# A change to a kernel

A Trainium2 kernel in raw Bass. Each change is traced through the code before it is run; then its result is given, and at the end why.

## The inputs

The reference program's inputs, by name, type and shape:

~~~text
x: float32 [32, 32, 128]
ctx_1024: float32 [32, 257, 128]
mask_BxSxS2_ik0: int32 [32, 32, 257]
mask_Bx1x1xS2_ik0: int32 [32, 1, 1, 257]
L0_xattn_Wq: float32 [128, 128]
L0_xattn_bq: float32 [128]
L0_xattn_Wk: float32 [128, 128]
L0_xattn_bk: float32 [128]
L0_xattn_Wv: float32 [128, 128]
L0_xattn_bv: float32 [128]
L0_xattn_Wo: float32 [128, 128]
L0_xattn_bo: float32 [128]
L0_attn_w_qkv: float32 [128, 384]
L0_attn_b_qkv: float32 [384]
L0_attn_w_proj: float32 [128, 128]
L0_attn_b_proj: float32 [128]
L0_ffn_ln_g: float32 [128]
L0_ffn_ln_b: float32 [128]
L0_ffn_abel_w: float32 [128, 128]
L0_ffn_abel_b: float32 [128]
L0_ffn_gate_w_moe: float32 [128, 8]
L0_ffn_gate_b_moe: float32 [8]
L0_ffn_w1: float32 [8, 128, 512]
L0_ffn_b1: float32 [8, 512]
L0_ffn_w2: float32 [8, 512, 128]
L0_ffn_b2: float32 [8, 128]
L0_ffn_gens: float32 [3, 128, 128]
L0_ffn_mix_w: float32 [256, 1]
L0_ffn_mix_b: float32 [1]
L1_xattn_Wq: float32 [128, 128]
L1_xattn_bq: float32 [128]
L1_xattn_Wk: float32 [128, 128]
L1_xattn_bk: float32 [128]
L1_xattn_Wv: float32 [128, 128]
L1_xattn_bv: float32 [128]
L1_xattn_Wo: float32 [128, 128]
L1_xattn_bo: float32 [128]
L1_attn_qK: float32 [128, 128]
L1_attn_qV: float32 [128, 128]
L1_attn_kK: float32 [128, 128]
L1_attn_kV: float32 [128, 128]
L1_attn_vK: float32 [128, 128]
L1_attn_vV: float32 [128, 128]
L1_attn_pK: float32 [128, 128]
L1_attn_pV: float32 [128, 128]
L1_attn_fK: float32 [512, 128]
L1_attn_fV: float32 [512, 128]
L1_ffn_router_w: float32 [8, 128]
L1_ffn_router_b: float32 [8]
L1_ffn_W: float32 [8, 128, 256]
L1_ffn_V: float32 [8, 128, 256]
L1_ffn_W_out: float32 [8, 256, 128]
~~~

## The kernel

This version passes the check below. Parts that the changes do not touch are left out, as marked.

~~~python
import concourse.bass as bass
from concourse import mybir
from contextlib import ExitStack
NB, NQ, NK, D = 32, 32, 257, 128
TOKENS = NB * NQ
P = 128
TILES = TOKENS // P
BPT = P // NQ
GROUPS = 2
TPG = TILES // GROUPS
GW = TPG * P
H, HD = 16, D // 16
HG = 4
HPG = H // HG
KC = NK // P
LAST = KC * P
NE, DF, DH = 8, 4 * D, 256
# ... lines 18 to 21 left out
def perceiver(nc, io, out_d):
    fp32, fp32r, i32, u32 = mybir.dt.float32, mybir.dt.float32r, mybir.dt.int32, mybir.dt.uint32
    ALU, ACT, AX = mybir.AluOpType, mybir.ActivationFunctionType, mybir.AxisListType.X
    ctx = ExitStack()
    with ctx:
        def sb(name, shape, dt=fp32):
            return ctx.enter_context(nc.sbuf_tensor(name, shape, dt))
# ... lines 29 to 33 left out
        in_stages.update({
            "scores": {"b": TILES, "c": GROUPS, "f3": TILES, "f": GROUPS, "fp": GROUPS, "ff": TILES},
            "max": {"b": TILES, "f3": GROUPS, "fp": GROUPS, "ff": TILES},
            "exp": {"b": TILES, "c": GROUPS, "f3": GROUPS, "f": GROUPS, "fp": GROUPS, "ff": TILES},
            "pT": {"b": TILES, "c": TILES, "f3": 3 * GROUPS, "f": TILES, "fp": GROUPS, "ff": TILES},
# ... lines 39 to 45 stand in the diff
            "x_bias": {st: GROUPS for st in "bce"}, "obT": {st: GROUPS for st in "ce"}, "projected": {st: GROUPS for st in "ce"},
            "x": {st: GROUPS for st in "cdef"}, "x_res": {st: GROUPS for st in "df"},
            "wT_p": {"m": 1, "b": 1, "d": 1, "f": 2, "g": 1}, "wT": {"m": 1, "b": 1, "d": 1, "f": 2, "g": 1},
# ... lines 49 to 57 left out
        def sem(name):
            name = stage_of(name)[1]
            if name not in sems:
                sems[name] = ctx.enter_context(nc.semaphore(name))
            return sems[name]
        def nth(name, n):
            stage, rest = stage_of(name)
            if stage is not None:
                stages = list(in_stages[rest])
                n = n + sum(in_stages[rest][st] for st in stages[:stages.index(stage)])
            return sem(name), n
# ... lines 69 to 71 left out
        hT = sb("hT", [P, TOKENS])
        qT = sb("qT", [P, TOKENS])
        kT = sb("kT", [P, TOKENS])
        oT = sb("oT", [P, TOKENS])
        aT = sb("aT", [P, TOKENS])
        r1 = sb("r1", [P, NB * KC * D])
        ctxT = sb("ctxT", [P, NB, NK])
        r3 = sb("r3", [P, 4096])
        r4 = sb("r4", [P, 4096])
        parts = sb("parts", [P, 4096])
        r6 = sb("r6", [P, 4096])
        ctx_last = sb("ctx_last", [NB, D])
        ident = sb("ident", [P, P])
        ones = sb("ones", [P, P])
        blk = sb("blk", [P, HG, HPG])
        head_mask = sb("head_mask", [P, HPG])
# ... lines 88 to 93 stand in the diff
        var_eps = sb("var_eps", [P, 2, TILES])
        rstd = sb("rstd", [P, 2, TILES])
        minus_half = sb("minus_half", [P, 2 * TILES])
# ... lines 97 to 101 left out
        w_qkv = sb("w_qkv", [P, 3 * D])
# ... lines 103 to 110 left out
        head_max = sb("head_max", [P, GROUPS, HG, TPG * HPG])
        head_sum = sb("head_sum", [P, GROUPS, HG, TPG * HPG])
        head_inv = sb("head_inv", [P, GROUPS, HG, TPG * HPG])
# ... lines 114 to 138 left out
        top8 = sb("top8", [P, TILES, 8])
        top_index = sb("top_index", [P, TILES, 8], u32)
        top_f = sb("top_f", [P, TILES, 2])
# ... lines 142 to 148 stand in the diff
        e_group = sb("e_group", [4 * HG, HG])
        e_last_in = sb("e_last_in", [P, 2, BPT * HG])
        e_v_last = sb("e_v_last", [BPT * HG, 2, D])
# ... lines 152 to 166 left out
        def group_bank(g, k):
            return bank[4 * g + k]
        def gx(t, g):
            return t[:, g * TPG:(g + 1) * TPG, :] if len(t.shape) == 3 else t[:, g * GW:(g + 1) * GW]
# ... lines 171 to 194 left out
        def link(eng, key, ins):
            eng.wait_ge(sem("step_" + key), mark(key, ins))
        def k_heads(g):
            return (r4 if g == 0 else r1)[:, 0:TPG * 512].rearrange("p (j b n) -> p j b n", j=TPG, b=BPT)
        def v_heads(g):
# ... lines 200 to 205 stand in the diff
            return r6[:, g * 2048:(g + 1) * 2048].rearrange("p (j a n) -> p j a n", j=TPG, a=HG)
        def b_probs(t):
            return r3[:, t * NK:(t + 1) * NK]
        def b_probsT(t):
            return r6[:, 1536 + t * LAST:1536 + (t + 1) * LAST]
        b_last = r6[:, 0:TILES * NB].rearrange("p (t b) -> p t b", t=TILES)
        b_lastT = r6[0:NB, 512:512 + TILES * P].rearrange("p (t n) -> p t n", t=TILES)
# ... lines 213 to 217 left out
        e_mask = [r6[:, i * BPT * NK:(i + 1) * BPT * NK].bitcast(i32).rearrange("p (b k) -> p b k", b=BPT) for i in range(2)]
        e_ctx = ring(r6, 2 * BPT * NK, LAST)
        e_probs = [(r3[:, b * HG * NK:(b + 1) * HG * NK] if b < 3 else r4[:, 0:HG * NK]).rearrange("p (g k) -> p g k", g=HG)
                   for b in range(BPT)]
        e_v = ring(kT, 0, LAST).rearrange("p b (c d) -> p b c d", c=KC)
        e_probsT = [r4[:, HG * NK + i * KC * 512:HG * NK + (i + 1) * KC * 512].rearrange("p (c g n) -> p c g n", c=KC, g=HG) for i in range(2)]
        e_inv_tok = aT[:, 0:2 * P].rearrange("p (s n) -> p s n", s=2)
        e_scaled = h[:, 0:2, :].rearrange("p s (h q) -> p s h q", h=HPG)
        F0 = 5 * BPT * NK
        w_v = r1[:, F0:F0 + 4 * D].rearrange("p (i d) -> p i d", i=4)
# ... lines 228 to 231 left out
        before = r1[:, G0:G0 + P]
# ... lines 233 to 235 left out
        def patterns(g):
            return r3[:, g * 2048:g * 2048 + 1536].rearrange("p (j i n) -> p j i n", j=TPG, i=3)
        def p_probs(g):
            return r3[:, g * 2048:g * 2048 + 512].rearrange("p (j n) -> p j n", j=TPG)
# ... lines 240 to 244 left out
        moe = kT[:, :].rearrange("p (t d) -> p t d", t=TILES)
        moeT = aT
        mixed = h
        def hidden(slot):
            return (r3 if slot == 0 else r4)[:, :].rearrange("p (c n) -> p c n", c=4)
        def nonabel_p(g, half):
            return bank[6 * g + half][:, 0:2 * (D + 1)].rearrange("p (j n) -> p j n", j=2)
        def x_part(part):
            return parts[:, part * TOKENS:(part + 1) * TOKENS]
        def w1_part(slot, part):
            at = 2 * TOKENS + (2 * slot + part) * DF
            return parts[:, at:at + DF]
# ... lines 257 to 266 left out
        def _(sp):
# ... lines 268 to 274 left out
            sp.dma_start(bo_row[:, :], io["L0_xattn_bo"].rearrange("(a n) -> a n", a=1).broadcast_to([P, D])).then_inc(sem("b_w_loaded"), 16)
# ... lines 276 to 281 left out
            sp.dma_start(w_qkv[:, :], io["L0_attn_w_qkv"]).then_inc(sem("c_w_loaded"), 16)
# ... lines 283 to 285 left out
            sp.dma_start(bproj_row[:, :], io["L0_attn_b_proj"].rearrange("(a n) -> a n", a=1).broadcast_to([P, D])).then_inc(sem("c_w_loaded"), 16)
# ... lines 287 to 297 left out
            ):
                sp.dma_start(dst, src).then_inc(sem("d_w_loaded"), 16)
# ... lines 300 to 303 left out
            sp.dma_start(bo1_row[:, :], io["L1_xattn_bo"].rearrange("(a n) -> a n", a=1).broadcast_to([P, D])).then_inc(sem("e_w_loaded"), 16)
            for i, name in enumerate(("qK", "kK", "vK")):
                sp.dma_start(w_b[:, i, :], io["L1_attn_" + name]).then_inc(sem("f_w_loaded"), 16)
            sp.dma_start(router_row[:, :], io["L1_ffn_router_b"].rearrange("(a n) -> a n", a=1).broadcast_to([P, NE])).then_inc(sem("g_w_loaded"), 16)
            sp.wait_ge(sem("b_av"), TILES)
            sp.dma_start(router_rows[:, :], io["L1_ffn_router_w"]).then_inc(sem("g_w_loaded"), 16)
            for i, name in enumerate(("qV", "kV", "vV", "pV")):
                sp.dma_start(w_v[:, i, :], io["L1_attn_" + name]).then_inc(sem("f_w_loaded"), 16)
# ... lines 312 to 325 left out
            def load_mask(t, slot):
                src = io["mask_Bx1x1xS2_ik0"].rearrange("b a c k -> (a c) (b k)")[:, bass.ds(t * BPT * NK, BPT * NK)]
                sp.dma_start(r6[:, slot * BPT * NK:(slot + 1) * BPT * NK].bitcast(i32),
                             src.broadcast_to([P, BPT * NK])).then_inc(sem(f"e_mask_loaded{slot}"), 16)
# ... lines 330 to 360 left out
            mh = minus_half[:, 0:n * TPG].rearrange("p (n t) -> p n t", n=n)
            nc.gpsimd.tensor_tensor(rstd[:, 0:n, sl], var_eps[:, 0:n, sl], mh, ALU.pow).then_inc(sem(ph + "_rstd"), 1)
        def pool_add_row(gp, ph, g, row, loaded):
# ... lines 364 to 378 stand in the diff
                tile = src[:, g * GW + j * P:g * GW + (j + 1) * P].rearrange("p (b k) -> p b k", b=BPT)
                i = nc.scalar.activation(v_in(g)[:, j, :, :].rearrange("p b (h k) -> p b h k", h=HPG),
                                         tile.unsqueeze(2).broadcast_to([P, BPT, HPG, NQ]), ACT.Copy)
            i.then_inc(sem(ph + "_v_in"), 1)
        def pool_inv_tok(gp, ph, g):
            gp.wait_ge(*nth(ph + "_inv", g + 1))
            for j in range(TPG):
                dst = h[:, g * TPG + j, :].rearrange("p (a h d) -> p a h d", a=HG, h=HPG)
                i = nc.gpsimd.tensor_copy(dst, head_inv[:, g, :, j * HPG:(j + 1) * HPG].unsqueeze(3).broadcast_to([P, HG, HPG, HD]))
            i.then_inc(sem(ph + "_inv_tok"), 1)
        def pool_split_w1(gp, ph, e, slot):
            loads, ups = (16, 8) if ph == "d" else (32, 4)
            w, high, low = w1[:, slot, :], w1_part(slot, 0), w1_part(slot, 1)
            if not (isinstance(e, int) and e < 2):
                gp.wait_ge(*nth(ph + "_up", ups * (e - 1)))
            wait_alone(gp, ph + f"_w1_loaded{slot}", loads // 2 * (e - slot) + loads)
            nc.gpsimd.tensor_copy(high.bitcast(fp32r), w).then_inc(sem(ph + "_w1_high"), 1)
            gp.wait_ge(*nth(ph + "_w1_high", e + 1))
            nc.gpsimd.tensor_tensor(low.bitcast(fp32r), w, high, ALU.subtract).then_inc(sem(ph + "_w1_split"), 1)
        def pool_split_other_w1(gp, ph):
            with gp.Fori(1, NE // 2) as pair_of_experts:
                for slot in range(2):
                    pool_split_w1(gp, ph, 2 * pair_of_experts + slot, slot)
        @block.gpsimd
        def _(gp):
            nc.gpsimd.memset(minus_half[:, :], -0.5)
            nc.gpsimd.memset(ident[:, :], 0.0)
# ... lines 406 to 411 left out
            link(gp, "g", nc.gpsimd.memset(last_mask[:, :, :], 1.0))
            def keep(t, pattern, base, chan, fill, op=ALU.is_ge):
                link(gp, "g", nc.gpsimd.affine_select(out=t, in_=t, compare_op=op, fill=fill, base=base,
                                                      pattern=pattern, channel_multiplier=chan))
            keep(ident[:, :], [[-1, P]], 0, 1, 1.0, ALU.not_equal)
            keep(blk[:, :, :], [[-NQ, HG], [-HD, HPG]], 0, 1, 0.0)
            keep(blk[:, :, :], [[NQ, HG], [HD, HPG]], HD - 1, -1, 0.0)
            keep(v_mask[:, :, :, :], [[0, HG], [-NQ, HPG], [0, HD]], 0, 1, 0.0)
            keep(v_mask[:, :, :, :], [[0, HG], [NQ, HPG], [0, HD]], NQ - 1, -1, 0.0)
# ... lines 421 to 425 left out
            link(gp, "g", nc.gpsimd.iota(iota_i[:, :], pattern=[[1, NE]], base=0, channel_multiplier=0))
# ... lines 427 to 432 left out
            link(gp, "g", nc.gpsimd.memset(before[:, :], 1.0))
            nc.gpsimd.affine_select(out=before[:, :], in_=before[:, :], compare_op=ALU.is_ge, fill=0.0, base=-1,
                                    pattern=[[1, P]], channel_multiplier=-1).then_inc(sem("g_before"), 1)
            for g in range(GROUPS):
# ... lines 437 to 444 stand in the diff
                pool_rstd(gp, "d", g, 2)
            for g in range(GROUPS):
                gp.wait_ge(*nth("d_normed", g + 1))
                nc.gpsimd.tensor_tensor(gx(x, g), gx(x, g), gx(res, g), ALU.add).then_inc(sem("d_x_res"), 1)
            for g in range(GROUPS):
                gp.wait_ge(*nth("d_x_res", g + 1))
                gp.wait_ge(sem("d_abel"), g + 1)
                nc.gpsimd.tensor_tensor(gx(x, g), gx(x, g), gx(abel, g), ALU.add).then_inc(sem("d_x_abel"), 1)
            pool_split_other_w1(gp, "d")
            def prepare_keys(t, slot, b):
# ... lines 455 to 459 left out
                if b == 0:
                    nc.gpsimd.tensor_copy(e_last_in[:, slot, :].rearrange("p (b g) -> p b g", b=BPT),
                                          ctxT[:, bass.ds(BPT * t, BPT), LAST:NK].broadcast_to([P, BPT, HG]))
                nc.gpsimd.tensor_copy(e_ctx[:, b, :], ctxT[:, bass.ds(BPT * t + b, 1), 0:LAST].rearrange("p a k -> p (a k)")).then_inc(sem("e_prep"), 1)
            def prepare_queries(t, slot, b):
                nc.gpsimd.tensor_tensor(e_q[:, b, :].rearrange("p (h q) -> p h q", h=HPG),
                                        qT[:, bass.ds(t * P + b * NQ, NQ)].unsqueeze(1).broadcast_to([P, HPG, NQ]),
                                        head_mask[:, :].unsqueeze(2).broadcast_to([P, HPG, NQ]), ALU.mult).then_inc(sem("e_q"), 1)
            def pool_step(t, slot, b):
                gp.wait_ge(sem("e_exp"), BPT * t + (b + 1))
                nc.gpsimd.tensor_tensor(e_p_last[:, b, b * HG:(b + 1) * HG], e_probs[b][:, :, LAST:NK].rearrange("p g a -> p (g a)"),
                                        ones[:, 0:HG], ALU.mult).then_inc(sem("e_p_last"), 1)
                gp.wait_ge(sem("e_inv"), BPT * t + (b + 1))
                nc.gpsimd.tensor_tensor(e_inv_tok[:, b % 2, :].rearrange("p (g f) -> p g f", g=HG),
                                        e_inv[:, b * HG:(b + 1) * HG].unsqueeze(2).broadcast_to([P, HG, NQ]),
                                        v_mask[:, :, :, :].rearrange("p g h d -> p g (h d)"), ALU.mult).then_inc(sem("e_inv_tok"), 1)
# ... lines 476 to 483 left out
                prepare_queries(0, 0, b)
            for g in range(GROUPS):
                pool_add_row(gp, "e", g, bo1_row, ("e_w_loaded", 16 * 8))
# ... lines 487 to 492 stand in the diff
                pool_inv_tok(gp, "f", g)
            for g in range(GROUPS):
                pool_rstd(gp, "f2", g, 1)
            for g in range(GROUPS):
                gp.wait_ge(sem("f_x2"), g + 1)
                nc.gpsimd.tensor_tensor(gx(x, g), gx(x, g), gx(res, g), ALU.add).then_inc(sem("f_x_res"), 1)
# ... lines 499 to 501 left out
        def dve_layer_norm(v, ph, g, src, twice=False):
            t0 = g * TPG
            for j in range(t0, t0 + TPG):
                i = nc.vector.bn_stats(stats[:, j, :], src[:, j, :])
            link(v, "v", i)
            for j in range(t0, t0 + TPG):
                i = nc.vector.bn_aggr(mean_var[:, j, :], stats[:, j, :])
            link(v, "v", i)
            var = mean_var[:, t0:t0 + TPG, 1:2].rearrange("p t a -> p (t a)")
            i = nc.vector.tensor_scalar(var_eps[:, 0, t0:t0 + TPG], var, EPS, None, ALU.add)
            if twice:
                i = nc.vector.tensor_scalar(var_eps[:, 1, t0:t0 + TPG], var, 1.0 + EPS, EPS * EPS, ALU.mult, ALU.add)
            i.then_inc(sem(ph + "_var"), 1)
        def dve_normalise(v, ph, g, src, n=0, dst=h, done="_h"):
            t0 = g * TPG
            v.wait_ge(*nth(ph + "_rstd", g + 1))
            for j in range(t0, t0 + TPG):
                i = nc.vector.tensor_scalar(dst[:, j, :], src[:, j, :], mean_var[:, j, 0:1], rstd[:, n, j:j + 1],
                                            ALU.subtract, ALU.mult)
            i.then_inc(sem(ph + done), 1)
        def pe_transpose_group(pe, g, src, k, ready):
            for s, n in ready:
                pe.wait_ge(*nth(s, n))
# ... lines 525 to 542 stand in the diff
                pe.wait_ge(*nth(ph + "_shifted", HG * (g + 1)))
                for j in range(TPG):
                    for b in range(BPT):
                        i = nc.tensor.matmul(group_bank(g, j)[:, b * P:(b + 1) * P], v_in(g)[:, j, b, :], vw, start=True, stop=True)
                    i.then_inc(sem(ph + "_v"), 1)
            for g in range(GROUPS):
                pe.wait_ge(*nth(ph + "_v_heads", TPG * (g + 1)))
                pe.wait_ge(*nth(ph + "_exp", g + 1))
                for j in range(TPG):
                    for a in range(HG):
                        i = nc.tensor.transpose(group_bank(g, j)[:, a * P:(a + 1) * P], probs(g)[:, a, j, :], ident[:, :])
                    i.then_inc(sem(ph + "_pT"), 1)
            for g in range(GROUPS):
                for j in range(TPG):
                    pe.wait_ge(*nth(ph + "_probsT", g * TPG + TPG))
                    for b in range(BPT):
                        for a in range(HG):
                            at = j * P + b * NQ
                            i = nc.tensor.matmul(group_bank(g, 0)[a * NQ:(a + 1) * NQ, at:at + NQ],
                                                 v_heads(g)[:, j, b, a * NQ:(a + 1) * NQ],
                                                 probsT(g)[:, j, a, b * NQ:(b + 1) * NQ],
                                                 start=True, stop=True, tile_position=(0, a * NQ))
                pe.wait_ge(*nth(ph + "_inv_tok", g + 1))
# ... lines 566 to 582 stand in the diff
            for g in range(GROUPS):
                for j in range(TPG):
                    v.wait_ge(*nth(ph + "_v", g * TPG + j + 1))
                    nc.vector.tensor_tensor(v_heads(g)[:, j, :, :], group_bank(g, j)[:, :].rearrange("p (b n) -> p b n", b=BPT),
# ... lines 587 to 594 stand in the diff
                nc.vector.tensor_tensor(oT[:, g * GW:(g + 1) * GW], group_bank(g, 0)[:, :], aT[:, g * GW:(g + 1) * GW],
                                        ALU.mult).then_inc(sem(ph + "_oT"), 1)
        def act_self_attention(a_, ph, v_src, v_ready):
            for g in range(GROUPS):
                act_v_in(a_, ph, g, v_src, v_ready)
            for g in range(GROUPS):
# ... lines 601 to 604 left out
                i.then_inc(sem(ph + "_exp"), 1)
# ... lines 606 to 610 left out
            for g in range(GROUPS):
                a_.wait_ge(*nth(ph + "_out", g + 1))
                nc.scalar.activation(aT[:, g * GW:(g + 1) * GW], group_bank(g, 1)[:, :], ACT.Copy).then_inc(sem(ph + "_inv_rows"), 1)
# ... lines 614 to 620 left out
        def dve_top2(v, ph):
            for t in range(TILES):
                i = nc.vector.max(out=top8[:, t, :], in_=logits[:, t, :])
            link(v, "v", i)
# ... lines 625 to 629 left out
            link(v, "v", nc.vector.tensor_copy(top_f[:, :, :], top_index[:, :, 0:2]))
            for k in range(2):
                i = nc.vector.tensor_tensor(pick[:, k, :, :], iota8[:, :].unsqueeze(1).broadcast_to([P, TILES, NE]),
                                            top_f[:, :, k:k + 1].broadcast_to([P, TILES, NE]), ALU.is_equal)
            if ph == "g":
                link(v, "v", i)
                nc.vector.tensor_tensor(picked[:, :, :], pick[:, 0, :, :], pick[:, 1, :, :], ALU.add).then_inc(sem("g_picked_before"), 1)
                for t in range(1, TILES):
                    v.wait_ge(sem("g_picked_before"), t)
                    nc.vector.tensor_tensor(picked_before[:, t, :], picked_before[:, t - 1, :], picked[:, t - 1, :], ALU.add).then_inc(sem("g_picked_before"), 1)
            v.wait_ge(*nth(ph + "_top_tanh", 1))
            nc.vector.tensor_scalar(top_p[:, 0, :], top_p[:, 1, :], -0.5, 0.5, ALU.mult, ALU.add)
            link(v, "v", nc.vector.tensor_scalar(top_p[:, 2, :], top_p[:, 1, :], 0.5, 0.5, ALU.mult, ALU.add))
            for k in range(2):
                i = nc.vector.tensor_tensor(pick[:, k, :, :], pick[:, k, :, :], top_p[:, 2 * k, :].unsqueeze(2).broadcast_to([P, TILES, NE]), ALU.mult)
            link(v, "v", i)
        def dve_accumulate(v, ph, e, groups=range(GROUPS)):
# ... lines 647 to 656 left out
        def _(pe):
# ... lines 658 to 699 left out
            nc.tensor.transpose(bank[7][:, 0:NB], ctx_last[:, :], ident[0:NB, 0:NB]).then_inc(sem("ctx_last_p"), 1)
            for n in range(NB // 2):
# ... lines 702 to 705 left out
                for b in range(2):
                    for c in range(KC):
                        i = nc.tensor.transpose(bank[n % 4][:, (b * KC + c) * P:(b * KC + c + 1) * P], ctx_keys[:, 2 * n + b, c, :], ident[:, :])
# ... lines 709 to 712 left out
            for g in range(GROUPS):
                for j in range(TPG):
                    t = g * TPG + j
                    for b in range(BPT):
                        i = nc.tensor.matmul(group_bank(g, j)[b * NQ:(b + 1) * NQ, 0:NK], kT[:, t * P + b * NQ:t * P + (b + 1) * NQ],
                                             ctxT[:, BPT * t + b, :], start=True, stop=True, tile_position=(0, b * NQ))
                    i.then_inc(sem("b_scores"), 1)
            for t in range(TILES):
                pe.wait_ge(*nth("b_exp", t + 1))
                for c in range(KC):
                    nc.tensor.transpose(bank[t][:, c * P:(c + 1) * P], b_probs(t)[:, c * P:(c + 1) * P], ident[:, :])
                pe.wait_ge(sem("b_last"), t + 1)
                nc.tensor.transpose(bank[t][0:NB, KC * P:KC * P + P], b_last[:, t, :], ident[:, :]).then_inc(sem("b_pT"), 1)
            for t in range(TILES):
                pe.wait_ge(*nth("b_probsT", t + 1))
                nc.tensor.matmul(bank[t][:, 0:D], b_lastT[:, t, :], ctx_last[:, :], start=True, stop=False)
                for c in range(KC):
                    for b in range(BPT):
                        i = nc.tensor.matmul(bank[t][b * NQ:(b + 1) * NQ, 0:D], b_probsT(t)[:, c * P + b * NQ:c * P + (b + 1) * NQ],
                                             ctx_keys[:, BPT * t + b, c, :], start=False, stop=c == KC - 1,
                                             tile_position=(0, b * NQ))
# ... lines 734 to 739 left out
            for g in range(GROUPS):
                pe.wait_ge(sem("b_voT"), g + 1)
                for j in range(TPG):
                    t = g * TPG + j
                    i = nc.tensor.matmul(group_bank(g, 3)[:, j * P:(j + 1) * P], aT[:, t * P:(t + 1) * P], w_aT[:, 2, :], start=True, stop=True)
# ... lines 745 to 748 left out
            for g in range(GROUPS):
                pe.wait_ge(*nth("c_hT", g + 1))
                nc.tensor.matmul(group_bank(g, 1)[:, :], w_qkv[:, D:2 * D], gx(hT, g), start=True, stop=True).then_inc(sem("c_k_p"), 1)
# ... lines 752 to 758 stand in the diff
                    t = g * TPG + j
                    i = nc.tensor.matmul(group_bank(g, 2)[:, j * P:(j + 1) * P], oT[:, t * P:(t + 1) * P], w_proj[:, :], start=True, stop=True)
                i.then_inc(sem("c_projected"), 1)
# ... lines 762 to 764 left out
            nc.tensor.transpose(group_bank(1, 1)[:, 0:4 * NE], b1_rows[:, :], ident[0:4 * NE, 0:4 * NE]).then_inc(sem("d_wT_p"), 1)
# ... lines 766 to 872 left out
            def scores(t, slot, b):
# ... lines 874 to 877 left out
                for g in range(HG):
                    rows = slice(g * NQ, (g + 1) * NQ)
                    nc.tensor.matmul(bank[g][:, 0:NK], e_q[rows, b, :], e_k[rows, b, :], start=True, stop=True,
                                     tile_position=(g * NQ, 0)).then_inc(sem("e_scores"), 1)
            def transpose_probs(t, slot, b):
# ... lines 883 to 885 left out
                nc.tensor.transpose(bank[7][0:BPT * HG, 2 * P:3 * P], e_p_last[:, b, :], ident[:, :]).then_inc(sem("e_p_last_p"), 1)
# ... lines 887 to 893 left out
            def outputs(t, slot, b):
# ... lines 895 to 904 left out
                nc.tensor.transpose(bank[7][:, P:2 * P], e_inv_tok[:, b % 2, :], ident[:, :]).then_inc(sem("e_out"), 1)
# ... lines 906 to 934 left out
            for i_ in range(3):
                i = nc.tensor.transpose(bank[2][:, i_ * P:(i_ + 1) * P], w_b[:, i_, :], ident[:, :])
            i.then_inc(sem("f_wT_p"), 1)
            for i_ in range(4):
                i = nc.tensor.transpose(bank[3][:, i_ * P:(i_ + 1) * P], f_k[:, i_, :], ident[:, :])
# ... lines 940 to 949 left out
            for g in range(GROUPS):
                pe.wait_ge(sem("f_patterns"), g + 1)
                for k in range(3):
                    for j in range(TPG):
                        i = nc.tensor.transpose(group_bank(g, k)[:, j * P:(j + 1) * P], patterns(g)[:, j, k, :], ident[:, :])
                    i.then_inc(sem("f3_pT"), 1)
            for g in range(GROUPS):
                pe.wait_ge(sem("f_aqT"), g + 1)
                nc.tensor.matmul(group_bank(g, 3)[:, :], w_v[:, 0, :], gx(hT, g), start=True, stop=True).then_inc(sem("f_q_p"), 1)
                pe.wait_ge(sem("f_akT"), g + 1)
                nc.tensor.matmul(group_bank(g, 0)[:, :], w_v[:, 1, :], gx(aT, g), start=True, stop=True).then_inc(sem("f_k_p"), 1)
# ... lines 961 to 967 stand in the diff
                    t = g * TPG + j
                    i = nc.tensor.matmul(group_bank(g, 2)[:, j * P:(j + 1) * P], oT[:, t * P:(t + 1) * P], w_aT[:, 3, :], start=True, stop=True)
                i.then_inc(sem("fp_scores"), 1)
            for g in range(GROUPS):
                pe.wait_ge(*nth("fp_exp", g + 1))
                for j in range(TPG):
                    i = nc.tensor.transpose(group_bank(g, 3)[:, j * P:(j + 1) * P], p_probs(g)[:, j, :], ident[:, :])
                i.then_inc(sem("fp_pT"), 1)
            for g in range(GROUPS):
                pe.wait_ge(sem("f_ppT"), g + 1)
                for j in range(TPG):
                    t = g * TPG + j
                    i = nc.tensor.matmul(group_bank(g, 0)[:, j * P:(j + 1) * P], aT[:, t * P:(t + 1) * P], w_v[:, 3, :], start=True, stop=True)
# ... lines 981 to 988 left out
            for g in range(GROUPS):
                for j in range(TPG):
                    pe.wait_ge(*nth("ff_exp", g * TPG + j + 1))
                    for c in range(4):
                        i = nc.tensor.transpose(group_bank(g, j)[:, c * P:(c + 1) * P], f_probs(g)[:, j, c, :], ident[:, :])
# ... lines 994 to 1001 left out
            nc.tensor.transpose(bank[2][:, 0:NE], router_rows[:, :], ident[0:NE, 0:NE]).then_inc(sem("g_wT_p"), 1)
# ... lines 1003 to 1049 left out
        def _(a_):
            def out_of_bank(dst, src, wait, done, bias=None, scale=None):
# ... lines 1052 to 1210 left out
        def _(v):
            eye3 = ident[:, :].unsqueeze(1).broadcast_to([P, 3, D])
            bank3 = bank[4][:, 0:3 * P].rearrange("p (i n) -> p i n", i=3)
            def dve_expm_step(n):
                if n == 0:
                    v.wait_ge(sem("gen_loaded"), 16)
                    nc.vector.scalar_tensor_tensor(taylor[:, :, :], gen[:, :, :], 1.0 / (ORDER << SQUARINGS), eye3, ALU.mult, ALU.add).then_inc(sem("taylor"), 1)
                elif n < ORDER:
                    v.wait_ge(sem("taylor_p"), n)
                    nc.vector.scalar_tensor_tensor(taylor[:, :, :], bank3, 1.0 / ((ORDER - n) << SQUARINGS), eye3, ALU.mult, ALU.add).then_inc(sem("taylor"), 1)
# ... lines 1221 to 1228 left out
            link(v, "v", nc.vector.tensor_reduce(head_mask[:, :], blk[:, :, :].rearrange("p g h -> p h g"), AX, ALU.add))
            link(v, "v", nc.vector.tensor_reduce(causal[:, :], causal4[:, :, :].rearrange("p b k -> p k b"), AX, ALU.add))
            i = nc.vector.tensor_copy(iota8[:, :], iota_i[:, :])
            link(v, "v", nc.vector.tensor_reduce(e_group[:, :], e_group16[:, :, :].rearrange("p b g -> p g b"), AX, ALU.add))
# ... lines 1233 to 1248 left out
            link(v, "v", nc.vector.tensor_scalar(b_mask, b_mask.bitcast(i32), 0, NEG, ALU.is_equal, ALU.mult))
            masked_at, max_at = {}, {}
            for t in range(TILES + 2):
                if t < TILES:
                    v.wait_ge(*nth("b_scores", t + 1))
                    masked_at[t] = mark("v", nc.vector.scalar_tensor_tensor(b_probs(t), bank[t][:, 0:NK], q_bk[:, t:t + 1], b_mask[:, t, :], ALU.add, ALU.add))
                if 1 <= t <= TILES:
                    v.wait_ge(sem("step_v"), masked_at[t - 1])
                    max_at[t - 1] = mark("v", nc.vector.tensor_reduce(row_max[:, t - 1:t], b_probs(t - 1), AX, ALU.max))
                if t >= 2:
                    v.wait_ge(sem("step_v"), max_at[t - 2])
                    nc.vector.tensor_scalar(row_max[:, TILES + t - 2:TILES + t - 1], row_max[:, t - 2:t - 1], -D ** -0.5, None, ALU.mult).then_inc(sem("b_max"), 1)
            for t in range(TILES):
                v.wait_ge(*nth("b_exp", t + 1))
                nc.vector.tensor_scalar(b_last[:, t, :], last_mask[:, t, :], b_probs(t)[:, LAST:NK], None, ALU.mult).then_inc(sem("b_last"), 1)
# ... lines 1264 to 1267 left out
            for g in range(GROUPS):
                v.wait_ge(*nth("b_x_bias", g + 1))
                v.wait_ge(*nth("b_out", g + 1))
                link(v, "v", nc.vector.tensor_tensor(gx(x, g), gx(x, g), group_bank(g, 3)[:, :].rearrange("p (j n) -> p j n", j=TPG), ALU.add))
            for g in range(GROUPS):
# ... lines 1273 to 1279 stand in the diff
                nc.vector.tensor_tensor(gx(x, g), gx(x, g), group_bank(g, 2)[:, :].rearrange("p (j n) -> p j n", j=TPG), ALU.add).then_inc(sem("c_x"), 1)
            v.wait_ge(*nth("c_x", GROUPS))
            for g in range(GROUPS):
# ... lines 1283 to 1290 left out
            link(v, "v", nc.vector.tensor_tensor(logits[:, :, :], bank[7][:, 0:TILES * NE].rearrange("p (t e) -> p t e", t=TILES),
                                                 gate_row[:, :].unsqueeze(1).broadcast_to([P, TILES, NE]), ALU.add))
            dve_top2(v, "d")
            by_expert = w_token[:, :, :].rearrange("p e t -> p t e")
            nc.vector.tensor_tensor(by_expert, pick[:, 0, :, :], pick[:, 1, :, :], ALU.add).then_inc(sem("d_w_token"), 1)
            for g in range(GROUPS):
                v.wait_ge(sem("d_abel_p"), g + 1)
                nc.vector.tensor_tensor(gx(abel, g), bank[6 + g][:, :].rearrange("p (j n) -> p j n", j=TPG),
                                        abel_row[:, :].unsqueeze(1).broadcast_to([P, TPG, D]), ALU.add).then_inc(sem("d_abel_s"), 1)
            nc.vector.tensor_scalar(mix_half[:, :], mix_b[:, :], 0.5, None, ALU.mult)
            for g in range(GROUPS):
                v.wait_ge(*nth("d_down", g + 1))
                for j in range(TPG):
                    t = g * TPG + j
                    i = nc.vector.tensor_scalar(moe[:, t, :], bank[4 + g][:, j * P:(j + 1) * P], w_token[:, 0, t:t + 1], None, ALU.mult)
                i.then_inc(sem("d_acc"), 1)
            for g in range(GROUPS):
                v.wait_ge(sem("d_moe_b2"), g + 1)
                v.wait_ge(*nth("d_acc", g + 1))
                nc.vector.tensor_tensor(gx(moe, g), bank[6 + g][:, :].rearrange("p (j n) -> p j n", j=TPG), gx(moe, g), ALU.add).then_inc(sem("d_acc"), 1)
            v.wait_ge(sem("d_abel"), GROUPS)
            for t in range(TILES):
                i = nc.vector.tensor_tensor_reduce(out=mixed[:, t, :], in0=abel[:, t, :], in1=mix_row[:, :], scale=1.0, scalar=0.0,
                                                   op0=ALU.mult, op1=ALU.add, accum_out=mix_z[:, 0, t:t + 1])
            link(v, "v", i)
# ... lines 1316 to 1352 left out
            def keys_out(t, slot, b):
                v.wait_ge(sem("e_prep"), BPT * t + (b + 1))
                v.wait_ge(sem("e_k_p"), BPT * t + (b + 1))
                nc.vector.scalar_tensor_tensor(e_k[:, b, :], bank[4][:, 0:NK], cols[:, BK1:BK1 + 1], e_keep[:, b, :], ALU.add, ALU.mult).then_inc(sem("e_k"), 1)
                nc.vector.tensor_scalar(e_add[:, b, :], e_keep[:, b, :], 1.0, 10000.0 * HD ** 0.5, ALU.subtract, ALU.mult).then_inc(sem("e_add"), 1)
            def last_values_out(t, slot, b):
                if b == 0:
                    v.wait_ge(sem("e_v_last_p"), t + 1)
                    nc.vector.tensor_tensor(e_v_last[:, slot, :].rearrange("p (g f) -> p g f", g=HG),
                                            bank[7][0:BPT * HG, 3 * P:4 * P].rearrange("p (g f) -> p g f", g=HG),
                                            e_group[:, :].unsqueeze(2).broadcast_to([BPT * HG, HG, NQ]), ALU.mult).then_inc(sem("e_v_last"), 1)
            def masked(t, slot, b):
                for g in range(HG):
# ... lines 1366 to 1369 left out
                    i = nc.vector.tensor_tensor_reduce(out=e_probs[b][:, g, :], in0=bank[g][:, 0:NK], in1=e_add[:, b, :], scale=1.0,
                                                       scalar=-3e38, op0=ALU.add, op1=ALU.max, accum_out=e_max[:, n:n + 1])
                i.then_inc(sem("e_max"), 1)
                v.wait_ge(sem("e_max"), BPT * t + (b + 1))
                nc.vector.tensor_scalar(e_nmax[:, b * HG:(b + 1) * HG], e_max[:, b * HG:(b + 1) * HG], -HD ** -0.5, None, ALU.mult).then_inc(sem("e_masked"), 1)
            def dve_step(t, slot, b):
# ... lines 1376 to 1384 left out
                nc.vector.tensor_copy(e_scaled[:, 0, :, :], bank[7][:, P:2 * P].rearrange("p (h q) -> p h q", h=HPG)).then_inc(sem("e_scale"), 1)
                v.wait_ge(sem("e_scale"), BPT * t + (b + 1))
                nc.vector.tensor_tensor(e_scaled[:, 1, :, :], bank[7][:, 0:P].rearrange("p (h q) -> p h q", h=HPG), e_scaled[:, 0, :, :],
                                        ALU.mult).then_inc(sem("e_scaled"), 1)
                v.wait_ge(sem("e_scaled"), BPT * t + (b + 1))
                nc.vector.tensor_reduce(oT[:, bass.ds(t * P + b * NQ, NQ)], e_scaled[:, 1, :, :].rearrange("p h q -> p q h"),
                                        AX, ALU.add).then_inc(sem("e_done"), 1)
# ... lines 1392 to 1396 left out
            for g in range(GROUPS):
                v.wait_ge(*nth("e_x_bias", g + 1))
                v.wait_ge(*nth("e_projected", g + 1))
                nc.vector.tensor_tensor(gx(x, g), gx(x, g), group_bank(g, 0)[:, :].rearrange("p (j n) -> p j n", j=TPG), ALU.add).then_inc(sem("e_x"), 1)
            v.wait_ge(*nth("e_x", GROUPS))
            for g in range(GROUPS):
                dve_layer_norm(v, "f", g, x, twice=True)
            for g in range(GROUPS):
# ... lines 1405 to 1410 stand in the diff
                    i = nc.vector.tensor_reduce(f_max[:, k0:k1, t:t + 1], scores_of(t), AX, ALU.max)
                link(v, "v", i)
                a, b = tiles[0], tiles[-1] + 1
                nc.vector.tensor_scalar(f_nmax[:, k0:k1, a:b], f_max[:, k0:k1, a:b], -D ** -0.5, None, ALU.mult).then_inc(sem(done), 1)
# ... lines 1415 to 1418 left out
            for g in range(GROUPS):
                v.wait_ge(*nth("f3_exp", g + 1))
                sl = slice(g * TPG, (g + 1) * TPG)
                link(v, "v", nc.vector.reciprocal(f_inv[:, 0:3, sl], f_sum[:, 0:3, sl]))
                for k in range(3):
# ... lines 1424 to 1430 stand in the diff
                link(v, "v", nc.vector.tensor_reduce(f_max[:, 3, sl], group_bank(g, 2)[:, :].rearrange("p (j n) -> p j n", j=TPG), AX, ALU.max))
                nc.vector.tensor_scalar(f_nmax[:, 3, sl], f_max[:, 3, sl], -D ** -0.5, None, ALU.mult).then_inc(sem("fp_max"), 1)
            for g in range(GROUPS):
                v.wait_ge(*nth("fp_exp", g + 1))
                sl = slice(g * TPG, (g + 1) * TPG)
                link(v, "v", nc.vector.reciprocal(f_inv[:, 3, sl], f_sum[:, 3, sl]))
                v.wait_ge(*nth("fp_out", g + 1))
                for j in range(TPG):
                    t = g * TPG + j
                    i = nc.vector.scalar_tensor_tensor(res[:, t, :], group_bank(g, 0)[:, j * P:(j + 1) * P], f_inv[:, 3, t:t + 1], res[:, t, :], ALU.mult, ALU.add)
# ... lines 1441 to 1445 left out
            for t in range(TILES):
                v.wait_ge(*nth("ff_scores", t + 1))
                link(v, "v", nc.vector.tensor_reduce(f_max[:, 4, t:t + 1], group_bank(t // TPG, t % TPG)[:, :], AX, ALU.max))
                nc.vector.tensor_scalar(f_nmax[:, 4, t:t + 1], f_max[:, 4, t:t + 1], -D ** -0.5, None, ALU.mult).then_inc(sem("ff_max"), 1)
# ... lines 1450 to 1452 left out
            for g in range(GROUPS):
                v.wait_ge(*nth("ff_exp", TPG * (g + 1)))
                sl = slice(g * TPG, (g + 1) * TPG)
                link(v, "v", nc.vector.reciprocal(f_inv[:, 4, sl], f_sum[:, 4, sl]))
                v.wait_ge(*nth("f_x_res", g + 1))
                v.wait_ge(*nth("ff_out", g + 1))
                for j in range(TPG):
                    t = g * TPG + j
                    i = nc.vector.scalar_tensor_tensor(x[:, t, :], group_bank(g, 0)[:, j * P:(j + 1) * P], f_inv[:, 4, t:t + 1], x[:, t, :], ALU.mult, ALU.add)
# ... lines 1462 to 1469 left out
            link(v, "v", nc.vector.tensor_tensor(logits[:, :, :], bank[7][:, 0:TILES * NE].rearrange("p (t e) -> p t e", t=TILES),
                                                 router_row[:, :].unsqueeze(1).broadcast_to([P, TILES, NE]), ALU.add))
            dve_top2(v, "g")
            def gated_hidden(e, slot):
                for n in range(4):
                    c, g = n // GROUPS, n % GROUPS
                    v.wait_ge(sem("g_silu"), 4 * e + (n + 1))
                    nc.vector.tensor_tensor(hidden(slot)[:, c, g * GW:(g + 1) * GW], bank[2 * (n % 2)][:, :], silu_b(n), ALU.mult).then_inc(sem("g_hidden"), 1)
# ... lines 1478 to 1480 left out
            link(v, "v", nc.vector.tensor_tensor(pick[:, 0, :, :], pick[:, 0, :, :], pick[:, 1, :, :], ALU.add))
            link(v, "v", nc.vector.tensor_tensor(by_expert, pick[:, 0, :, :], kept[:, :, :], ALU.mult))
# ... lines 1483 to 1491 left out
            for g in range(GROUPS):
                v.wait_ge(*nth("g_acc", 2 * NE + (g + 1)))
                nc.vector.tensor_tensor(gx(x, g), gx(x, g), gx(moe, g), ALU.add).then_inc(sem("x_final"), 1)
_OUT = ((32, 32, 128), "float32")
def kernel(**inputs):
# ... lines 1497 to 1502 left out
    for name, value in inputs.items():
        a = _np.ascontiguousarray(value)
        arrays[f"in_{name}"] = a
        io[name] = nc.dram_tensor(f"in_{name}", a.shape, _mybir.dt.from_np(a.dtype), kind="ExternalInput").ap()
# ... lines 1507 to 1510 left out
~~~

## The check

Each version is built for the chip and then run in the instruction-level simulator with its race detector on. The run must end, and the outputs must be finite and agree with the reference within bounds. A version can fail by a data race, a semaphore race, a deadlock, NaN or inf, wrong values, a read of memory that it has not written, or a refusal by the build. The simulator fills memory that was never written with NaN and refuses most reads of bytes that still belong to an earlier tile.

## Change 1, to the kernel above

~~~diff
--- before.py
+++ after.py
@@ -39,7 +39,7 @@
             "out": {"c": GROUPS, "f": GROUPS, "fp": GROUPS, "ff": GROUPS},
         })
         in_stages.update({name: {"c": n, "f": n} for name, n in
-                          (("v_in", GROUPS), ("v", TILES), ("v_heads", TILES), ("k_heads", GROUPS), ("shifted", GROUPS * HG), ("inv_tok", GROUPS),
+                          (("v_in", GROUPS), ("v", TILES), ("v_heads", TILES), ("k_heads", 1), ("k_heads_late", GROUPS), ("sums", GROUPS), ("shifted", GROUPS * HG), ("inv_tok", GROUPS),
                            ("inv_rows", GROUPS), ("oT", GROUPS), ("k_p", GROUPS), ("kT", GROUPS))})
         in_stages.update({
             "q_p": {st: GROUPS for st in "bcef"}, "qT": {st: GROUPS for st in "bcef"},
@@ -88,6 +88,7 @@
         v_mask = sb("v_mask", [P, HG, HPG, HD])
         causal4 = sb("causal4", [P, BPT, NQ])
         causal = sb("causal", [P, NQ])
+        ident_r = sb("ident_r", [P, P])
         last_mask = sb("last_mask", [P, TILES, NB])
         stats = sb("stats", [P, TILES, 6])
         mean_var = sb("mean_var", [P, TILES, 2])
@@ -142,7 +143,8 @@
         top_p = sb("top_p", [P, 3, TILES])
         pick = sb("pick", [P, 2, TILES, NE])
         w_token = sb("w_token", [P, NE, TILES])
-        w_tokenT = sb("w_tokenT", [NE, TOKENS])
+        w_tokenT = r6[0:NE, 3 * TOKENS:4 * TOKENS]
+        causal_r = parts[:, 0:512]
         w_e = sb("w_e", [P, 4, D])
         bo1_row = sb("bo1_row", [P, D])
         e_group16 = sb("e_group16", [4 * HG, BPT, HG])
@@ -200,6 +202,10 @@
             return (r4 if g == 0 else r1)[:, TPG * 512:2 * TPG * 512].rearrange("p (j b n) -> p j b n", j=TPG, b=BPT)
         def probs(g):
             return r3[:, g * 2048:(g + 1) * 2048].rearrange("p (a j n) -> p a j n", a=HG, j=TPG)
+        def probs_rows(g):
+            return r3[:, g * 2048:(g + 1) * 2048].rearrange("p (m k) -> p m k", k=NQ)
+        def quarter_sums(g):
+            return aT[:, g * GW:(g + 1) * GW].rearrange("p (m k) -> p m k", k=NQ // 4)
         def v_in(g):
             return r6[:, g * 2048:(g + 1) * 2048].rearrange("p (j b n) -> p j b n", j=TPG, b=BPT)
         def probsT(g):
@@ -364,15 +370,29 @@
             gp.wait_ge(*nth(loaded[0], loaded[1]))
             gp.wait_ge(*nth(ph + "_h", g + 1))
             nc.gpsimd.tensor_tensor(gx(x, g), gx(x, g), row[:, :].unsqueeze(1).broadcast_to([P, TPG, D]), ALU.add).then_inc(sem(ph + "_x_bias"), 1)
-        def dve_k_heads(v, ph, g):
-            v.wait_ge(*nth(ph + "_kT", g + 1))
-            for j in range(TPG):
-                src = kT[:, g * GW + j * P:g * GW + (j + 1) * P].rearrange("p (b k) -> p b k", b=BPT)
-                i = nc.vector.tensor_tensor(
-                    k_heads(g)[:, j, :, :].rearrange("p b (h k) -> p b h k", h=HPG),
-                    src.unsqueeze(2).broadcast_to([P, BPT, HPG, NQ]),
-                    head_mask[:, :].unsqueeze(1).unsqueeze(3).broadcast_to([P, BPT, HPG, NQ]), ALU.mult)
+        def keys_by_head(engine, g, j):
+            src = kT[:, g * GW + j * P:g * GW + (j + 1) * P].rearrange("p (b k) -> p b k", b=BPT)
+            return engine.tensor_tensor(
+                k_heads(g)[:, j, :, :].rearrange("p b (h k) -> p b h k", h=HPG),
+                src.unsqueeze(2).broadcast_to([P, BPT, HPG, NQ]),
+                head_mask[:, :].unsqueeze(1).unsqueeze(3).broadcast_to([P, BPT, HPG, NQ]), ALU.mult)
+        def dve_k_heads(v, ph):
+            v.wait_ge(*nth(ph + "_kT", 1))
+            for j in range(2):
+                i = keys_by_head(nc.vector, 0, j)
             i.then_inc(sem(ph + "_k_heads"), 1)
+        def pool_k_heads(gp, ph):
+            for g in range(GROUPS):
+                gp.wait_ge(*nth(ph + "_kT", g + 1))
+                for j in range(2 * (1 - g), TPG):
+                    i = keys_by_head(nc.gpsimd, g, j)
+                i.then_inc(sem(ph + "_k_heads_late"), 1)
+        def pool_sums(gp, ph, g):
+            gp.wait_ge(*nth(ph + "_exp", g + 1))
+            each = probs_rows(g)
+            half = h[:, :, :].rearrange("p t d -> p (t d)").rearrange("p (m k) -> p m k", k=NQ // 2)
+            link(gp, "g", nc.gpsimd.tensor_tensor(half, each[:, :, 0:NQ // 2], each[:, :, NQ // 2:NQ], ALU.add))
+            nc.gpsimd.tensor_tensor(quarter_sums(g), half[:, :, 0:NQ // 4], half[:, :, NQ // 4:NQ // 2], ALU.add).then_inc(sem(ph + "_sums"), 1)
         def act_v_in(a_, ph, g, src, ready):
             a_.wait_ge(*nth(ready, g + 1))
             for j in range(TPG):
@@ -437,8 +457,10 @@
                 pool_rstd(gp, "c", g, 1)
             for g in range(GROUPS):
                 pool_add_row(gp, "c", g, bproj_row, ("c_w_loaded", 16 * 6))
-            for e in range(2):
-                pool_split_w1(gp, "d", e, e)
+            pool_k_heads(gp, "c")
+            for g in range(GROUPS):
+                pool_split_w1(gp, "d", g, g)
+                pool_sums(gp, "c", g)
             for g in range(GROUPS):
                 pool_inv_tok(gp, "c", g)
             for g in range(GROUPS):
@@ -487,6 +509,9 @@
             over_batches(gp, pool_step)
             for g in range(GROUPS):
                 pool_rstd(gp, "f", g, 2)
+            pool_k_heads(gp, "f")
+            for g in range(GROUPS):
+                pool_sums(gp, "f", g)
             for e in range(2):
                 pool_split_w1(gp, "g", e, e)
             for g in range(GROUPS):
@@ -525,18 +550,25 @@
             for j in range(TPG):
                 i = nc.tensor.transpose(group_bank(g, k)[:, j * P:(j + 1) * P], src[:, g * TPG + j, :], ident[:, :])
             return i
-        def pe_self_attention(pe, ph, vw):
+        def pe_self_attention(pe, ph, vw, causal_mask):
             for g in range(GROUPS):
                 pe.wait_ge(*nth(ph + "_qT", g + 1))
-                pe.wait_ge(*nth(ph + "_k_heads", g + 1))
-                for j in range(TPG):
+                if causal_mask:
+                    pe.wait_ge(sem("f_causal"), 1)
+                    pe.wait_ge(*nth(ph + "_kT", g + 1))
+                    for a in range(HG):
+                        nc.tensor.matmul(group_bank(g, a)[:, :], ident_r[:, :].bitcast(fp32r), causal_r[:, :].bitcast(fp32r), start=True, stop=False)
+                pe.wait_ge(*nth(ph + "_k_heads", 1))
+                for j in range(TPG):
+                    if j == 2 * (1 - g):
+                        pe.wait_ge(*nth(ph + "_k_heads_late", g + 1))
                     for a in range(HG):
                         for b in range(BPT):
                             at = g * GW + j * P + b * NQ
                             i = nc.tensor.matmul(group_bank(g, a)[b * NQ:(b + 1) * NQ, j * P:(j + 1) * P],
                                                  qT[a * NQ:(a + 1) * NQ, at:at + NQ],
                                                  k_heads(g)[a * NQ:(a + 1) * NQ, j, b, :],
-                                                 start=True, stop=True, tile_position=(a * NQ, b * NQ))
+                                                 start=not causal_mask, stop=True, tile_position=(a * NQ, b * NQ))
                 i.then_inc(sem(ph + "_scores"), 1)
             for g in range(GROUPS):
                 pe.wait_ge(*nth(ph + "_v_in", g + 1))
@@ -566,17 +598,13 @@
                 for j in range(TPG):
                     i = nc.tensor.transpose(group_bank(g, 1)[:, j * P:(j + 1) * P], h[:, g * TPG + j, :], ident[:, :])
                 i.then_inc(sem(ph + "_out"), 1)
-        def dve_self_attention(v, ph, causal_mask):
-            for g in range(GROUPS):
-                dve_k_heads(v, ph, g)
+        def dve_self_attention(v, ph):
+            dve_k_heads(v, ph)
             for g in range(GROUPS):
                 v.wait_ge(*nth(ph + "_scores", g + 1))
                 for a in range(HG):
                     s = group_bank(g, a)[:, :].rearrange("p (m k) -> p m k", k=NQ)
                     d = probs(g)[:, a, :, :].rearrange("p j n -> p (j n)").rearrange("p (m k) -> p m k", k=NQ)
-                    if causal_mask:
-                        link(v, "v", nc.vector.tensor_tensor(d, s, causal[:, :].unsqueeze(1).broadcast_to([P, TPG * HPG, NQ]), ALU.add))
-                        s = d
                     link(v, "v", nc.vector.tensor_reduce(head_max[:, g, a, :], s, AX, ALU.max))
                     nc.vector.tensor_tensor(d, s, head_max[:, g, a, :].unsqueeze(2).broadcast_to([P, TPG * HPG, NQ]),
                                             ALU.subtract).then_inc(sem(ph + "_shifted"), 1)
@@ -587,8 +615,8 @@
                                             v_mask[:, :, :, :].rearrange("p g h d -> p (g h d)").unsqueeze(1).broadcast_to([P, BPT, P]),
                                             ALU.mult).then_inc(sem(ph + "_v_heads"), 1)
             for g in range(GROUPS):
-                v.wait_ge(*nth(ph + "_exp", g + 1))
-                link(v, "v", nc.vector.tensor_reduce(head_sum[:, g, :, :], r3[:, g * 2048:(g + 1) * 2048].rearrange("p (m k) -> p m k", k=NQ), AX, ALU.add))
+                v.wait_ge(*nth(ph + "_sums", g + 1))
+                link(v, "v", nc.vector.tensor_reduce(head_sum[:, g, :, :], quarter_sums(g), AX, ALU.add))
                 nc.vector.reciprocal(head_inv[:, g, :, :], head_sum[:, g, :, :]).then_inc(sem(ph + "_inv"), 1)
             for g in range(GROUPS):
                 v.wait_ge(*nth(ph + "_inv_rows", g + 1))
@@ -752,7 +780,7 @@
                 nc.tensor.matmul(group_bank(g, 2)[:, :], w_qkv[:, 0:D], gx(hT, g), start=True, stop=True).then_inc(sem("c_q_p"), 1)
             for g in range(GROUPS):
                 pe.wait_ge(*nth("c_qT", g + 1))
-            pe_self_attention(pe, "c", w_qkv[:, 2 * D:3 * D])
+            pe_self_attention(pe, "c", w_qkv[:, 2 * D:3 * D], False)
             for g in range(GROUPS):
                 pe.wait_ge(*nth("c_obT", g + 1))
                 for j in range(TPG):
@@ -961,7 +989,7 @@
             for g in range(GROUPS):
                 pe.wait_ge(*nth("f_qT", g + 1))
                 pe.wait_ge(*nth("f_kT", g + 1))
-            pe_self_attention(pe, "f", w_v[:, 2, :])
+            pe_self_attention(pe, "f", w_v[:, 2, :], True)
             for g in range(GROUPS):
                 pe.wait_ge(*nth("f_oT", g + 1))
                 for j in range(TPG):
@@ -1273,7 +1301,7 @@
                 dve_layer_norm(v, "c", g, x)
             for g in range(GROUPS):
                 dve_normalise(v, "c", g, x)
-            dve_self_attention(v, "c", False)
+            dve_self_attention(v, "c")
             for g in range(GROUPS):
                 v.wait_ge(*nth("c_x_bias", g + 1))
                 v.wait_ge(*nth("c_projected", g + 1))
@@ -1405,6 +1433,9 @@
                 dve_normalise(v, "f", g, x, n=1)
             for g in range(GROUPS):
                 dve_normalise(v, "f", g, x, dst=res, done="_normed")
+            nc.vector.tensor_copy(ident_r[:, :].bitcast(fp32r), ident[:, :])
+            nc.vector.tensor_copy(causal_r.bitcast(fp32r).rearrange("p (m k) -> p m k", k=NQ),
+                                  causal[:, :].unsqueeze(1).broadcast_to([P, TPG * HPG, NQ])).then_inc(sem("f_causal"), 1)
             def negative_max(ph, kinds, tiles, scores_of, done):
                 k0, k1 = kinds
                 for t in tiles:
@@ -1424,7 +1455,7 @@
                     i = nc.vector.tensor_tensor(patterns(g)[:, :, k, :], patterns(g)[:, :, k, :],
                                                 f_inv[:, k, sl].unsqueeze(2).broadcast_to([P, TPG, D]), ALU.mult)
                 i.then_inc(sem("f_patterns"), 1)
-            dve_self_attention(v, "f", True)
+            dve_self_attention(v, "f")
             for g in range(GROUPS):
                 v.wait_ge(*nth("fp_scores", g + 1))
                 sl = slice(g * TPG, (g + 1) * TPG)
~~~

### Trace

1. The hunks in order:
- `k_heads` count per phase goes from GROUPS to 1. `k_heads_late` and `sums` are added, GROUPS each in c and f.
- `ident_r` [128,128] is new.
- `w_tokenT` moves to `r6[0:8, 3072:4096]`, and `causal_r` is `parts[:, 0:512]`.
- `probs_rows` is a view of r3, and `quarter_sums` a view of aT.
- Key heads split between DVE (g=0, j=0,1) and Pool (the rest). `pool_sums` uses h as scratch.
- Pool's order in c and f changes.
- PE gets a causal matmul in fp32r, new waits, and `start=not causal_mask`.
- DVE loses the causal add, and the sum reads `quarter_sums`.
- The call sites change, and DVE makes `ident_r` and `causal_r` in f.

2. Counts. `nth` adds the totals of earlier stages.
- `k_heads`: DVE increments once in c (1) and once in f (2). PE waits `nth(ph + "_k_heads", 1)`, so 1 and 2.
- `k_heads_late`: Pool reaches 1, 2 in c and 3, 4 in f, matching the waits for g+1.
- `sums`: 1, 2, then 3, 4, matching DVE's waits.
- `f_causal` has one increment and a wait of 1.
Each semaphore has one incrementing engine, so no foreign increment can meet a wait.

3. Does PE read every key head after its write? For g=0, PE waits on `k_heads` before j=0, and on late 1 at `j == 2 * (1 - g)`, that is j=2. DVE writes j=0,1 and Pool j=2,3. For g=1 the late wait is at j=0 for value 2, and Pool writes `range(0, 4)`. Every slice is covered, in both phases.

4. May Pool write r4[0:2048] and r1[0:2048] as early as `_kT` allows? In c, `c_kT` follows `c_k_p`, which waits `c_hT`, which needs `c_h` from DVE. PE is past the phase b outputs that read `ctx_keys` by then. In f, PE issues `f3_pT` for both groups, waiting `f_patterns` 2, before `f_k_p`. So kT(0) already implies that DVE finished both pattern groups, the point from which DVE formerly wrote the heads. `w_v` starts at 5140 in r1, outside 0:2048.

5. Is there a cycle? In c, Pool does `pool_rstd`, `pool_add_row`, `pool_k_heads`, then split 0, sums 0, split 1, sums 1, inv_tok. `pool_k_heads` needs kT only, which needs nothing later from Pool. DVE runs heads, shifts, v_heads, then waits sums. `c_exp` needs ACT after `shifted`. PE's pT waits v_heads and exp, neither of which needs sums. The split waits a weight load that already stood before inv_tok. In f the sums come before the splits, and exp needs nothing from those. No cycle is visible.

6. The scratch h. `half` has 64 × 16 = 1024 elements, all of h (8 × 128), so sums(0) also overwrites group 1's half of h. Does a reader of that half remain? PE waits both groups' qT before the self-attention, hence both hT transposes are done before any scores. `pool_sums` waits exp(1), later than that. In f the same holds through `f_qT` for both groups; `h` from `dve_normalise` has gone to hT.

7. Within Pool, the second add reads `half` after `link`, so the read after write is closed by a semaphore. Then sums(1) writes `half` after sums(0) read it, with no wait on `f_sums` between. This is a write after read on one engine over the same partitions. The Trainium skill's GPSIMD page says core k starts instruction N+1 when it finishes its own share of N, and each core owns 16 partitions, so no core overtakes its own read. The same reasoning covers `pool_inv_tok(0)` writing h after sums(1). The page's warning about another core's partitions does not apply to these elementwise operations.

8. aT[:, g*512:(g+1)*512] as 64 × 8 sums. Earlier readers: phase b's `b_voT` matmuls, before c on PE; in f the `f_k_p` matmul on `gx(aT, g)`, before kT and so before exp. Next writer: ACT `inv_rows`, after `_out`, which waits `inv_tok`, which waits `_inv`, after DVE's reduce. Closed at both ends. The reduce takes [128,64,8] to 64 values, into `head_sum` of 4 × 16.

9. The causal matmul. `causal_r` is 16 repeats of 32, 512 columns, one bank. The identity product puts causal[p,k] at column m*32+k, the layout the removed add used. `start=True` clears and then sets the bits over all four quadrants. By those bits the 32×32 matmuls with `start=False` then add on the chip, each to its own block once. The row tile for bank a is always a, and the full-array matmul stands ahead in program order; the skill's tensor page says MATMULs complete in that order.

10. Are the banks free when the causal matmuls start? They come after qT(g+1), kT(g+1) and the earlier waits on both groups. They skip `k_heads`, which formerly ordered PE behind DVE's position. DVE's earlier bank reads all precede `f_patterns`, already implied by step 4. Evacuation of `f_v`-side bank 2 lies in ACT lines left out; the old scores wait covered it only through kT as well. After the matmuls, DVE reads the bank directly, and the v matmuls wait `shifted`, as in c.

11. Sources. `ident_r` is written on DVE just ahead of `causal_r`, whose increment covers both on the in-order queue. Both are written through `bitcast(fp32r)`. parts[0:512] was `x_part(0)` in d, long read; the g splits start at 2048. Other f users of parts are not printed.

12. `w_tokenT` at r6 3072:4096. `probsT` of c overlaps it but is read before d. `e_ctx` starts at 2056 and, with four slots of 256, would end at 3080, overlapping 8 columns. Pool reaches `prepare_keys` only after `pool_split_other_w1`, which waits `d_up` 48. DVE adds `d_moe_b2` right after expert 0, and the down banks 4+g are shared, so the `w_tokenT` reads appear to precede. Masks end at 2056. The exact PE order there is left out. Space shrinks by 4096 − 512 bytes.

13. Forecast: no printed line gives a fault. The riskiest new access is Pool's overwriting of all of h in `pool_sums`, closed by the wait on `_exp` behind both groups' qT. Residual risk is the r6 overlap and hidden users of parts, either of which would be a race.

Verdict before the run: it passes the check (chance of passing: 76 in 100).

### Result

The version failed with a data race.

~~~text
RaceCondition: Single-core race (core 0)
WRITE(h) without proper synchronization with prior op READ(h) which is Pool instruction #49, but this WRITE is only synchronized with Pool instructions through #48.
Prior Instruction I-352 :  PL TensorTensor wait:S[step_g]>=15 out=[dt.float32@aT_set+512:[[1024, 128], [1, 512]]] in=[dt.float32@h_set:[[1024, 128], [16, 64], [1, 8]], dt.float32@h_set+8:[[1024, 128], [16, 64], [1, 8]]] op=AluOpType.add  update:S[sums]++1
Current Instruction I-354 :  PL TensorCopy wait:S[inv]>=9 out=[dt.float32@h_set:[[1024, 128], [1, 128]]] in=[dt.float32@head_inv_set:[[128, 128], [16, 4], [1, 4], [0, 8]]] 
~~~

## Why change 1 failed

Another version passed the same check. Against the failing version:

~~~diff
--- before.py
+++ after.py
@@ -389,6 +389,8 @@
                 i.then_inc(sem(ph + "_k_heads_late"), 1)
         def pool_sums(gp, ph, g):
             gp.wait_ge(*nth(ph + "_exp", g + 1))
+            if g:
+                gp.wait_ge(*nth(ph + "_sums", g))
             each = probs_rows(g)
             half = h[:, :, :].rearrange("p t d -> p (t d)").rearrange("p (m k) -> p m k", k=NQ // 2)
             link(gp, "g", nc.gpsimd.tensor_tensor(half, each[:, :, 0:NQ // 2], each[:, :, NQ // 2:NQ], ALU.add))
@@ -401,6 +403,7 @@
                                          tile.unsqueeze(2).broadcast_to([P, BPT, HPG, NQ]), ACT.Copy)
             i.then_inc(sem(ph + "_v_in"), 1)
         def pool_inv_tok(gp, ph, g):
+            gp.wait_ge(*nth(ph + "_sums", GROUPS))
             gp.wait_ge(*nth(ph + "_inv", g + 1))
             for j in range(TPG):
                 dst = h[:, g * TPG + j, :].rearrange("p (a h d) -> p a h d", a=HG, h=HPG)
@@ -557,7 +560,7 @@
                     pe.wait_ge(sem("f_causal"), 1)
                     pe.wait_ge(*nth(ph + "_kT", g + 1))
                     for a in range(HG):
-                        nc.tensor.matmul(group_bank(g, a)[:, :], ident_r[:, :].bitcast(fp32r), causal_r[:, :].bitcast(fp32r), start=True, stop=False)
+                        nc.tensor.matmul(group_bank(g, a)[:, :], ident_r[:, :].bitcast(fp32r), causal_r.bitcast(fp32r), start=True, stop=False)
                 pe.wait_ge(*nth(ph + "_k_heads", 1))
                 for j in range(TPG):
                     if j == 2 * (1 - g):
@@ -568,7 +571,7 @@
                             i = nc.tensor.matmul(group_bank(g, a)[b * NQ:(b + 1) * NQ, j * P:(j + 1) * P],
                                                  qT[a * NQ:(a + 1) * NQ, at:at + NQ],
                                                  k_heads(g)[a * NQ:(a + 1) * NQ, j, b, :],
-                                                 start=not causal_mask, stop=True, tile_position=(a * NQ, b * NQ))
+                                                 start=not causal_mask, stop=not causal_mask or j == TPG - 1, tile_position=(a * NQ, b * NQ))
                 i.then_inc(sem(ph + "_scores"), 1)
             for g in range(GROUPS):
                 pe.wait_ge(*nth(ph + "_v_in", g + 1))
~~~

In `pool_sums(gp, "c", 1)` the second add, I-352, reads the whole of h through `half` and writes `aT_set+512`. It waits `S[step_g]>=15`, the `link` on the first add just before it, likely #48. Next on Pool comes `pool_inv_tok(gp, "c", 0)`, whose copy I-354 writes h[0:128] and waits only `S[inv]>=9`, that is 8 counts of phase b plus 1. That ninth count is DVE's reciprocal for group 0, which needs only the first `_sums` count. Nothing Pool has waited on covers #49, I-352 itself.

The rule comes from the message: for this checker, queue position on Pool does not order a write after an earlier read; a wait or an explicit drain must cover it.

`gp.wait_ge(*nth(ph + "_sums", GROUPS))` waits for I-352's own increment and so orders the reported pair: a real ordering. The wait under `if g:` does the same between the two `pool_sums` calls. In f these calls are adjacent; in c the `_w1_high` wait of split 1, on a later Pool instruction, likely covered that pair.

On a chip, both operands of h start at partition 0 and span 128 partitions, so each Q7 core touches its own 16. The Trainium skill's GPSIMD page says a core starts the next instruction after finishing its share of the last, so this pair should do no harm there (not run); the page and the message disagree on whether the wait is needed.

The trace in hindsight. Step 7 went wrong. It reached the exact pair and closed it with "The same reasoning covers `pool_inv_tok(0)` writing h after sums(1)". It assumed that per-core order on the chip settles the race detector too. The printed Pool code gave a hint, though each case there includes a read after a write: `keep` runs each in-place step through `link`, `pool_split_w1` waits `_w1_high` before its second instruction, and `pool_sums` itself links its two adds. Counting the semaphore would have shown the gap: the first `_inv` count needs the first `_sums` count only, while `half` spans all 1024 columns, group 0's included.

In the earlier kernel `pool_inv_tok` also wrote h, but no printed Pool instruction shortly before it read h.

Step 7 closed the two sums calls by the same reasoning, which leaves the same gap in f: sums(1) waits only `f_exp` and writes `half`, and no wait covers the second add of sums(0). In c a split with its `_w1_high` wait stands between the two calls. Step 13 named h as the riskiest access but credited only `_exp`, which orders other engines' readers. Its residual doubts about r6 and parts are untouched in the passing version, which passed.

To carry over. When a change makes a Pool instruction read a scratch buffer that the next Pool instructions overwrite, find the wait or explicit drain that covers that very read, since this checker does not accept Pool queue order. Count which group's increment the wait actually names.
